# A change to a kernel

A Trainium2 kernel in raw Bass. Each change is traced through the code before it is run; then its result is given, and at the end why.

## The inputs

From the reference program:

~~~python
kernel_name = 'mk_seq_postln_d2_jaxref_r4_35d30b'
~~~

The reference program's inputs, by name, type and shape:

~~~text
L0_attn_hidden_states: float32 [2, 1024, 512]
L0_attn_W_in: float32 [512, 2096]
L0_attn_conv_w: float32 [1056, 4]
L0_attn_conv_b: float32 [1056]
L0_attn_A_log: float32 [16]
L0_attn_D_skip: float32 [16]
L0_attn_dt_bias: float32 [16]
L0_attn_norm_w: float32 [1024]
L0_attn_W_out: float32 [1024, 512]
L0_ffn_weight: float32 [512, 512]
L0_ffn_scale: float32 [512]
L1_attn_w_y: float32 [512, 512]
L1_attn_b_y: float32 [512]
L1_attn_w_x: float32 [512, 512]
L1_attn_b_x: float32 [512]
L1_attn_conv_w: float32 [4, 512]
L1_attn_conv_b: float32 [512]
L1_attn_a_param: float32 [512]
L1_attn_w_ig: float32 [512, 512]
L1_attn_b_ig: float32 [512]
L1_attn_w_ag: float32 [512, 512]
L1_attn_b_ag: float32 [512]
L1_attn_w_out: float32 [512, 512]
L1_attn_b_out: float32 [512]
L1_ffn_gate_w: int32 [2048, 512]
L1_ffn_gate_scale: float32 [2048]
L1_ffn_up_w: int32 [2048, 512]
L1_ffn_up_scale: float32 [2048]
L1_ffn_down_w: int32 [512, 2048]
L1_ffn_down_scale: float32 [512]
~~~

## The kernel

This version passes the check below. Parts that the changes do not touch are left out, as marked.

~~~python
from contextlib import ExitStack
import concourse.bass as bass
from concourse import mybir
P = 128
D = 512
KD = D // P
F32 = mybir.dt.float32
F32R = mybir.dt.float32r
I32 = mybir.dt.int32
ACT = mybir.ActivationFunctionType
ALU = mybir.AluOpType
EPS = 1e-5
# ... lines 13 to 34 left out
        self.sem, self.value = sem, value
    def wait(self, eng, count):
        eng.wait_ge(self.sem, self.value + count)
class Order:
    def __init__(self, eng, sem):
        self.eng, self.sem, self.count = eng, sem, 0
    def __call__(self, ins):
        self.after(self.mark(ins))
    def mark(self, ins):
        self.count += 1
        ins.then_inc(self.sem, 1)
# ... lines 46 to 48 left out
def wait(eng, sem, value):
    if not isinstance(value, int) or value > 0:
        eng.wait_ge(sem, value)
def inverse_root(pool, order, v, powers, out):
    order(pool.tensor_tensor(v, v, powers[:, 0:1].broadcast_to(v.shape), ALU.add))
    return pool.tensor_tensor(out, v, powers[:, 1:2].broadcast_to(v.shape), ALU.pow)
def mamba2(nc, signals, psum, ident, powers, x_in, x_turned, x_out, da_d, c_d, w_x, w_bc, w_gate, w_out, conv, head_terms, d_skip, norm_w, fill, space, following):
    T = 256
    B = 2
    C = T // P
    NT = x_in.shape[0] // (B * C)
    NS = NT * B
    DI = w_x.shape[1]
    M = DI // P
    H = head_terms.shape[0]
    HD = DI // H
    N = 16
    G = 2
    HG = H // G
    R = 2
    Q = 4
    HQ = H // Q
# ... lines 71 to 73 left out
    def sem(name):
        return signals("a_" + name)
    sb = Sbuf(nc, *space)
# ... lines 77 to 87 left out
    L = [sb(f"a_L{j}", [P, H, P], F32) for j in range(C)]
    xdt = sb("a_xdt", [P, C, DI], F32)
    S = sb("a_S", [P, B, G, HQ * HD], F32)
    tmp = sb("a_tmp", [P, G, HQ * HD], F32)
    ex = sb("a_ex", [P, G, T], F32)
    scan_end = sb.at
    wo = (sb("a_woh", [P, M, D], F32R), sb("a_wol", [P, M, D], F32R))
# ... lines 95 to 98 left out
    stage = [sb_y(f"a_stage{i}", [P, 2 * D], F32) for i in range(4)]
    sg = sb("a_sg", [P, M, T], F32)
    xs.append(sb("a_xs1", [P, M, T], F32))
    xr = sb("a_xr", [P, C, D], F32)
# ... lines 103 to 110 left out
    hold = sb("a_hold", [P, 1], F32)
    stats = sb("a_stats", [P, C, 6], F32)
    mv = sb("a_mv", [P, C, 4], F32)
# ... lines 114 to 125 left out
    by_head = slice(Z0, Z0 + H)
# ... lines 127 to 135 left out
    ps_o = (ps_m, psum[:, 6])
# ... lines 137 to 139 left out
    s_x, s_xr, s_st = ([sem(f"{n}{j}") for j in range(C)] for n in ("x", "xr", "st"))
# ... lines 141 to 145 left out
        sem(n) for n in ("xp", "pre", "acc", "xc", "xs", "halo", "xtr", "xdt", "dx"))
# ... lines 147 to 152 left out
        sem(n) for n in ("ya", "yg", "yh", "sq", "yl", "tree", "ssqp", "rv", "rs"))
    s_op, s_res, s_var, s_std, s_done = (sem(n) for n in ("op", "res", "var", "std", "done"))
    s_dve, s_pool, s_act = sem("dve_order"), sem("pool_order"), sem("act_order")
    pieces = [(w_bc.rearrange("(k p) n -> p k n", p=P), wb[0], wb[1], KD, None)]
    for w_dram, w in ((w_x, wx), (w_gate, wg)):
        for p in range(4):
            own = slice(2 * p * P, (2 * p + 2) * P)
            pieces.append((w_dram.rearrange("(k p) n -> p k n", p=P)[:, :, own], w[0][:, :, own], w[1][:, :, own], KD, None))
# ... lines 161 to 165 left out
    def staged(i):
        w, n = pieces[i][1], pieces[i][3]
        if n is None:
            return following[i - NW][0]
        return stage[i % 4][:, 0:n * w.shape[2]].rearrange("p (a n) -> p a n", a=n)
    def chunk(dram, s, j):
        return dram[s % B * NT * C + s // B * C + j]
    def heads(q):
        return slice(q * HQ, (q + 1) * HQ)
    def cols(j):
        return slice(j * P, (j + 1) * P)
    def rows(r):
        return slice(r * 64, (r + 1) * 64)
    def ks(j):
        return slice(j * KD // C, (j + 1) * KD // C)
    def sync(sp, following_stage):
        def load_x(s):
            for j in range(C):
                wait(sp, s_xl, C * (s - 1) + j + 1)
                sp.dma_start(xf[:, ks(j), :], x_turned[s % B * NT + s // B, :, ks(j), :]).then_inc(s_x[j], 16)
# ... lines 186 to 195 left out
        def residual(s):
            for j in range(C):
                wait(sp, s_st[j], 16 * s)
                sp.dma_start(xr[:, j, :], chunk(x_in, s, j)).then_inc(s_xr[j], 16)
        def store(s):
            for j in range(C):
                sp.wait_ge(s_done, C * s + j + 1)
                sp.dma_start(chunk(x_out, s, j), xr[:, j, :]).then_inc(s_st[j], 16)
# ... lines 204 to 248 left out
        for j in range(C):
            sp.wait_ge(s_st[j], 16 * NS)
    def gpsimd(pool, following_stage):
        order = Order(pool, s_pool)
# ... lines 253 to 267 left out
        for r in range(R):
            own = mask[rows(r)]
            pool.affine_select(out=own, in_=own, compare_op=ALU.is_ge, fill=0.0, base=0,
                               pattern=[[-N, HQ]], channel_multiplier=1).then_inc(s_const, 1)
            pool.wait_ge(s_const, 12 + HQ + 2 * r)
            pool.affine_select(out=own, in_=own, compare_op=ALU.is_ge, fill=0.0, base=N - 1,
                               pattern=[[N, HQ]], channel_multiplier=-1).then_inc(s_const, 1)
        pool.wait_ge(s_const, 15 + HQ)
        def tree(n):
            j = n % C
            sq = sg[:, :, cols(j)]
            pool.wait_ge(s_sq, n + 1)
            order(pool.tensor_tensor(sq[:, 0:4], sq[:, 0:4], sq[:, 4:8], ALU.add))
            order(pool.tensor_tensor(sq[:, 0:2], sq[:, 0:2], sq[:, 2:4], ALU.add))
            pool.tensor_tensor(sq[:, 0], sq[:, 0], sq[:, 1], ALU.add).then_inc(s_tree, 1)
# ... lines 283 to 286 left out
        def norm(n):
            j = n % C
            pool.wait_ge(s_var, n + 1)
            order(inverse_root(pool, order, mv[:, j, 1:2], powers, mv[:, j, 2:3]))
            order(pool.tensor_tensor(mv[:, j, 3:4], mv[:, j, 0:1], powers[:, 3:4], ALU.mult))
            pool.tensor_tensor(mv[:, j, 3:4], mv[:, j, 3:4], mv[:, j, 2:3], ALU.mult).then_inc(s_std, 1)
# ... lines 293 to 322 left out
    def scalar(act, following_stage):
        order = Order(act, s_act)
        def high_piece(i):
            _, hi, _, _, m = pieces[i]
            act.wait_ge(s_stage[i % 4], 16 * (i // 4 + 1))
            if m is None:
# ... lines 329 to 361 left out
        def high_y(n):
# ... lines 363 to 367 left out
            act.activation(ygh[j], xs[s % 2][:, :, cols(j)], ACT.Copy).then_inc(s_yh, 1)
        def square(n):
            s, j = n // C, n % C
            act.activation(sg[:, :, cols(j)], xs[s % 2][:, :, cols(j)], ACT.Square, scale=DI ** -0.5).then_inc(s_sq, 1)
# ... lines 372 to 379 left out
        def silu(s, q):
            act.wait_ge(s_xc, M * s + 2 * q + 2)
            own = xs[s % 2][:, 2 * q:2 * q + 2, :]
            act.activation(own, own, ACT.Silu).then_inc(s_xs, 1)
        def tokens(s, q):
# ... lines 385 to 388 left out
            for j in range(C):
                for i in range(HQ):
                    h = q * HQ + i
                    ins = act.activation(xdt[:, j, h * HD:(h + 1) * HD], ps_t[:, q % 2, 2 * j + i // 2, i % 2 * HD:(i % 2 + 1) * HD],
                                         ACT.Copy, scale=dt[:, j, h:h + 1])
            ins.then_inc(s_xdt, 1)
        def skip(s, q):
            act.wait_ge(s_xtr, 4 * s + q + 1)
            for m in (2 * q, 2 * q + 1):
                ins = act.activation(xs[s % 2][:, m, :], xs[s % 2][:, m, :], ACT.Copy, scale=dsk[:, m:m + 1])
            ins.then_inc(s_dx, 1)
# ... lines 400 to 403 left out
        def own_heads(n):
            act.wait_ge(s_stp, n + 1)
            wait(act, s_su, G * n)
            for i in range(HQ):
                ins = act.activation(tmp.rearrange("p g (h d) -> p g h d", h=HQ)[:, :, i, :],
                                     ps_m.rearrange("p (g h d) -> p g h d", g=G, h=HQ)[:, :, i, :], ACT.Copy, scale=mask[:, i:i + 1])
            ins.then_inc(s_stm, 1)
        def normalize(n):
            j = n % C
            act.wait_ge(s_std, n + 1)
            act.activation(xr[:, j, :], xr[:, j, :], ACT.Identity, bias=mv[:, j, 3:4], scale=mv[:, j, 2:3]).then_inc(s_done, 1)
# ... lines 415 to 494 left out
    def vector(dve, following_stage):
        order = Order(dve, s_dve)
        scanned = {}
        def low_piece(i):
            _, hi, lo, _, m = pieces[i]
            dve.wait_ge(s_whi, i + 1)
            if m is None:
                dve.tensor_tensor(lo, staged(i), hi.bitcast(F32), ALU.subtract).then_inc(s_wlo, 1)
            else:
                for k in range(2):
                    ins = dve.scalar_tensor_tensor(out=lo[:, k, :], in0=staged(i)[:, k, :], scalar=nrm[:, m + k:m + k + 1],
                                                   in1=hi[:, k, :].bitcast(F32), op0=ALU.mult, op1=ALU.subtract)
                ins.then_inc(s_wlo, 1)
        def taps(dst, src, vec, done):
            for k in range(3):
                ins = dve.scalar_tensor_tensor(out=dst, in0=src[:, k:k + T], scalar=vec[:, k:k + 1], in1=dst, op0=ALU.mult, op1=ALU.add)
                if k < 2:
                    order(ins)
            ins.then_inc(done, 1)
        def turn(s):
            for j in range(C):
                dve.wait_ge(s_xh, C * s + j + 1)
                dve.tensor_tensor(xtl[:, ks(j), :], xf[:, ks(j), :], xth[:, ks(j), :].bitcast(F32), ALU.subtract).then_inc(s_xl, 1)
# ... lines 518 to 525 left out
        def mean_sq(n):
            j = n % C
            dve.wait_ge(s_sp, n + 1)
            dve.tensor_scalar(rs[:, j, 0:1], ps_q[:, j:j + 1], EPS, None, ALU.add).then_inc(s_rv, 1)
        def residual(n):
# ... lines 531 to 535 left out
            dve.scalar_tensor_tensor(out=out, in0=ps_o[j], scalar=rs[:, j, 1:2], in1=out, op0=ALU.mult, op1=ALU.add).then_inc(s_res, 1)
            dve.wait_ge(s_res, n + 1)
            order(dve.bn_stats(stats[:, j, :], out))
            dve.memset(hold, 0.0)
            dve.bn_aggr(mv[:, j, 0:2], stats[:, j, :]).then_inc(s_var, 1)
        def normalize(n):
            j = n % C
            out = xr[:, j, :]
            dve.wait_ge(s_std, n + 1)
            dve.tensor_scalar(out, out, mv[:, j, 0:1], mv[:, j, 2:3], ALU.subtract, ALU.mult).then_inc(s_done, 1)
        def conv_pair(s, p):
# ... lines 547 to 550 left out
            for k in range(3):
                for m in pair:
# ... lines 553 to 557 left out
                    ins = dve.scalar_tensor_tensor(out=out, in0=xpre[:, m, k:k + T], scalar=cvec[:, m, k:k + 1], in1=out,
                                                   op0=ALU.mult, op1=ALU.add)
                    if k < 2:
                        tapped[m] = order.mark(ins)
                    else:
                        ins.then_inc(s_xc, 1)
        def cumulate(s):
            dve.wait_ge(s_exd, 16 * G * HG * (s + 1))
            for g in range(G):
                for j in range(C):
                    last = order.mark(dve.tensor_tensor_scan(ex[:, g, cols(j)], ex[:, g, cols(j)], zero.broadcast_to([P, P]), 1.0, ALU.mult, ALU.add))
# ... lines 569 to 572 left out
            dve.tensor_tensor(ex, ex, exc.unsqueeze(1).broadcast_to([P, G, T]), ALU.mult).then_inc(s_ex, 1)
        def scan(n, half):
            s, j = n // C, n % C
            if half == 0:
                dve.wait_ge(s_L[j], 16 * s + 16)
                order(dve.memset(L[j][:, :, 0:1], 0.0))
            for q in (2 * half, 2 * half + 1):
                own = L[j][:, heads(q), :].rearrange("p h t -> p (h t)")
                scanned[j] = order.mark(dve.tensor_tensor_scan(own, own, ident4.rearrange("p h t -> p (h t)"), 0.0, ALU.mult, ALU.add))
        def weigh(n):
# ... lines 583 to 586 left out
            dve.tensor_tensor(bw[:, j], btok[:, j, :].unsqueeze(1).broadcast_to([P, H, N]),
                              L[j][:, :, P - 1:P].broadcast_to([P, H, N]), ALU.mult).then_inc(s_bw, 1)
        def mix(n, r):
# ... lines 590 to 592 left out
            own = L[j].rearrange("p (g r h) t -> p g r (h t)", g=G, r=R)[:, :, r, :].rearrange("p g (h t) -> p g h t", h=HQ)
            dve.tensor_tensor(own, own, gs[:, j, :].unsqueeze(1).unsqueeze(1).broadcast_to([P, G, HQ, P]), ALU.mult).then_inc(s_mx, 1)
        def update(n):
# ... lines 596 to 599 left out
            for g in range(G):
                dve.scalar_tensor_tensor(out=S[:, b, g, :], in0=S[:, b, g, :], scalar=et[:, g, j:j + 1], in1=tmp[:, g, :],
                                         op0=ALU.mult, op1=ALU.add).then_inc(s_su, 1)
        def output(n, r):
# ... lines 604 to 606 left out
            own = xs[s % 2].rearrange("p (g r m) t -> p g r m t", g=G, r=R)[:, :, r, :, cols(j)]
            dve.tensor_tensor(own, ps_y[:, r].rearrange("p (g m) t -> p g m t", g=G), own, ALU.add).then_inc(s_ya, 1)
        def gating(n):
            s, j = n // C, n % C
            own = xs[s % 2][:, :, cols(j)]
            dve.wait_ge(s_ya, R * (n + 1))
            dve.wait_ge(s_sg, 4 * (s + 1))
            dve.tensor_tensor(own, own, sg[:, :, cols(j)], ALU.mult).then_inc(s_yg, 1)
        def low(n):
# ... lines 616 to 618 left out
            dve.tensor_tensor(ygl[j], xs[s % 2][:, :, cols(j)], ygh[j].bitcast(F32), ALU.subtract).then_inc(s_yl, 1)
# ... lines 620 to 626 left out
        dve.tensor_scalar(nega, nega, -1.0, None, ALU.mult).then_inc(s_prep, 1)
# ... lines 628 to 705 left out
    def tensor(pe, following_stage):
# ... lines 707 to 712 left out
        def bc(s):
            pe.wait_ge(s_xl, C * s + C)
            wait(pe, s_stm, C * (s - 1) + 1)
            wait(pe, s_res, C * (s - 2) + 1)
            three(ps_m[:, 0:T], lambda i, k: wb[i][:, k, :], lambda c, k: x[c][:, k, :], 0, KD, KD).then_inc(s_bp, 1)
        def turn_steps(s):
            pe.wait_ge(s_dt, s + 1)
            wait(pe, s_gs, s)
            for j in range(C):
                last = pe.transpose(ps_f[:, 256 + j * H:256 + (j + 1) * H], steps[:, cols(j)], ident[by_head, by_head])
            last.then_inc(s_zt, 1)
        def gram(s):
            pe.wait_ge(s_cs, s + 1)
            pe.wait_ge(s_rdt, s + 1)
            for j in range(C):
                pe.transpose(ps_f[:, j * N:(j + 1) * N], bcs[0:N, cols(j)], ident[0:N, 0:N])
            for j in range(C):
                last = pe.matmul(ps_f[:, 256 + j * P:256 + (j + 1) * P], bcs[0:N, cols(j)], cs[:, cols(j)], start=True, stop=True)
            last.then_inc(s_gp, 1)
        def out_proj(n, half):
            s, j = n // C, n % C
            y = (ygh[j], ygl[j])
            if half == 0:
# ... lines 736 to 742 left out
            last = three(ps_o[j], lambda i, k: y[i][:, k, :], lambda c, k: wo[c][:, k, :], 4 * half, 4 * half + 4, M)
            if half:
                last.then_inc(s_op, 1)
        def sum_sq(n):
# ... lines 747 to 750 left out
            pe.matmul(ps_q[:, j:j + 1], sg[:, 0, cols(j)], ones, start=True, stop=True).then_inc(s_sp, 1)
        def x_proj(s, p):
# ... lines 753 to 758 left out
            for half in range(2):
                m = 2 * p + half
                last = three(ps_r[:, p % 2, half, :], lambda i, k: wx[i][:, k, m * P:(m + 1) * P], lambda c, k: x[c][:, k, :], 0, KD, KD)
            last.then_inc(s_xp, 1)
        def x_turn(s, q):
            pe.wait_ge(s_xs, 4 * s + q + 1)
            wait(pe, s_xdt, 4 * s + q - 2 + 1)
            for j in range(C):
                for i in range(2):
                    last = pe.transpose(ps_t[:, q % 2, 2 * j + i, :], xs[s % 2][:, 2 * q + i, cols(j)], ident)
# ... lines 769 to 779 left out
        def state(n):
# ... lines 781 to 783 left out
            if j == 0:
                wait(pe, s_res, C * (s - 1) + 1)
# ... lines 786 to 797 left out
        def scan_out(n):
# ... lines 799 to 804 left out
            wait(pe, s_res, C * s)
            for i in range(2):
                for g in range(G):
                    for r in range(R):
                        last = pe.matmul(ps_y[:, r, 2 * g + i, :], S[rows(r), b, g, i * P:(i + 1) * P], ex[rows(r), g, cols(j)],
# ... lines 810 to 872 left out
    last = {"transposes": (s_xdt, 4 * NS), "projections": (s_sg, 4 * NS), "residual": (s_res, C * NS), "mean_sq": (s_rv, C * NS),
            "gate": (s_gate, 4 * NS), "output": (s_op, C * NS), "low_output": (s_yl, C * (NS - 1)),
            "again": {"small": Again(s_small, 64), "late": Again(s_L[0], 16 * NS), "down": Again(s_L[1], 16 * NS),
                      "x": [Again(s_stage[i], 16 * len(range(i, len(pieces), 4))) for i in range(4)],
                      "st": [Again(s_st[j], 16 * NS) for j in range(C)], "r": [Again(s_xr[j], 16 * NS) for j in range(C)]}}
    split = [(s_wlo, NW + 1 + i) for i in range(len(following))]
    return (sync, gpsimd, scalar, vector, tensor), last, split, (scan_at, scan_end, sb.end, at_xf, at_xs)
def bounded_rg_lru(nc, signals, psum, ident, powers, x_in, x_out, scale, vectors, b_out, W, split, last, spaces, room, ahead):
    T = 256
    B = 2
    C = T // P
    NT = x_in.shape[0] // (B * C)
    NS = B * NT
    M = KD
# ... lines 887 to 889 left out
    def sem(name):
        return signals("c_" + name)
    sb, sb_early, sb_tokens, sb_main = (Sbuf(nc, *space) for space in spaces)
    xb = [None, None]
    room["slot0"] = sb_early.at
    xb[0] = sb_early("c_xb0", [P, C, D], F32)
    room["ob"] = sb_early.at
    ob = sb_early("c_ob", [P, C, D], F32)
# ... lines 898 to 905 left out
    xb[1] = sb("c_xb1", [P, C, D], F32)
    room["scl"] = sb.at
    scl = sb("c_scl", [P, D], F32)
# ... lines 909 to 911 left out
    hold = sb("c_hold", [P, 1], F32)
    stats = sb("c_stats", [P, C, 6], F32)
    mv = sb("c_mv", [P, C, 4], F32)
# ... lines 915 to 931 left out
    xb.append(sb_main("c_xb2", [P, C, D], F32))
    bo = sb_main("c_bo", [P, D], F32)
# ... lines 934 to 936 left out
    ps_o = psum[:, 2:4]
# ... lines 938 to 941 left out
    s_st = [sem(f"st{j}") for j in range(C)]
# ... lines 943 to 946 left out
        sem(n) for n in ("xb", "pre", "edge", "acc", "conv", "cvh", "cvl"))
    s_yp, s_y, s_ig, s_ag, s_gx, s_ga, s_a, s_a2, s_gc, s_one, s_mu, s_hchain = (
        sem(n) for n in ("yp", "y", "ig", "ag", "gx", "ga", "a", "a2", "gc", "one", "mu", "hchain"))
    s_hy, s_hyh, s_hyl, s_bo, s_out, s_res, s_var, s_std, s_ln = (
        sem(n) for n in ("hy", "hyh", "hyl", "bo", "out", "res", "var", "std", "ln"))
    s_dve, s_pool = sem("dve_order"), sem("pool_order")
    def chunk(dram, s, j):
        return dram[s % B * NT * C + s // B * C + j]
    def cols(j):
        return slice(j * P, (j + 1) * P)
# ... lines 957 to 960 left out
    def sync(sp):
        def load_x(s):
            for j in range(C):
                wait(sp, s_ln, C * (s - SLOTS) + j + 1)
                sp.dma_start(slot(s)[:, j, :], chunk(x_in, s, j)).then_inc(s_x[s % SLOTS][j], 16)
        def store(s):
            for j in range(C):
                sp.wait_ge(s_ln, C * s + j + 1)
                sp.dma_start(chunk(x_out, s, j), finished(s)[:, j, :]).then_inc(s_st[j], 16)
# ... lines 970 to 972 left out
        def main(following_stage):
# ... lines 974 to 991 left out
            for j in range(C):
                sp.wait_ge(s_st[j], 16 * NS)
        return {"load_x": load_x, "constants": constants, "main": main}
    def gpsimd(pool):
        order = Order(pool, s_pool)
# ... lines 997 to 999 left out
        def bound(s):
# ... lines 1001 to 1004 left out
            order(pool.tensor_scalar(f, nm, TINY, None, ALU.add))
            order(pool.tensor_tensor(f, f, powers[:, 3:4].broadcast_to([P, C]), ALU.pow))
            pool.wait_ge(s_th, s + 1)
            order(pool.tensor_tensor(f, f, th, ALU.mult))
            order(pool.tensor_tensor(g, f, nrm, ALU.mult))
            order(pool.tensor_scalar(g, g, TINY, None, ALU.max))
            order(pool.tensor_tensor(g, g, powers[:, 3:4].broadcast_to([P, C]), ALU.pow))
            order(pool.tensor_scalar(g, g, LIMIT, 1.0, ALU.mult, ALU.min))
            pool.tensor_tensor(f, f, g, ALU.mult).then_inc(s_f, 1)
# ... lines 1014 to 1017 left out
        def norm(s):
            for j in range(C):
                pool.wait_ge(s_var, C * s + j + 1)
                inverse_root(pool, order, mv[:, j, 1:2], powers, mv[:, j, 2:3]).then_inc(s_std, 1)
        def out_bias(s):
            for j in range(C):
                pool.wait_ge(s_xt, C * s + j + 1)
                pool.tensor_tensor(slot(s)[:, j, :], slot(s)[:, j, :], bo, ALU.add).then_inc(s_bo, 1)
# ... lines 1026 to 1034 left out
        def main(following_stage):
# ... lines 1036 to 1038 left out
            for s in range(NS):
# ... lines 1040 to 1046 left out
                pool.tensor_tensor(gx, gx, cv, ALU.mult).then_inc(s_gc, 1)
# ... lines 1048 to 1056 left out
    def scalar(act):
        def turn_in(s):
            if s == 0:
                act.wait_ge(*last["low_output"])
            for j in range(C):
                act.wait_ge(s_bt, C * s + j + 1)
                act.activation(bxh[:, :, cols(j)], ps_t[:, j], ACT.Copy).then_inc(s_bh, 1)
        def square(s):
            for j in range(C):
                act.wait_ge(s_ob, C * s + j + 1)
                act.activation(ps_o[:, j, :], ob[:, j, :], ACT.Square, accum_out=ssq[:, j:j + 1]).then_inc(s_ssq, 1)
# ... lines 1068 to 1070 left out
        def turn(s):
            for j in range(C):
                act.wait_ge(s_xt, C * s + j + 1)
                act.activation(xth[:, :, cols(j)], ps_t[:, j], ACT.Copy).then_inc(s_xh, 1)
# ... lines 1075 to 1150 left out
    def vector(dve):
        order = Order(dve, s_dve)
        def turn_in(s):
            for j in range(C):
                dve.wait_ge(s_bh, C * s + j + 1)
                dve.tensor_tensor(bxl[:, :, cols(j)], ps_t[:, j], bxh[:, :, cols(j)].bitcast(F32), ALU.subtract).then_inc(s_bl, 1)
        def scaled(s):
            if s == 0:
                dve.wait_ge(s_small, 32)
            for j in range(C):
                dve.wait_ge(s_bm, C * s + j + 1)
                wait(dve, s_st[j], 16 * (s - SLOTS + 1))
                dve.tensor_tensor(ob[:, j, :], ps_o[:, j, :], scl, ALU.mult).then_inc(s_ob, 1)
        def bounded(s):
            dve.wait_ge(s_f, s + 1)
            for j in range(C):
                own = slot(s)[:, j, :]
                dve.wait_ge(s_x[s % SLOTS][j], 16 * (s // SLOTS + 1))
                order(dve.scalar_tensor_tensor(out=own, in0=ob[:, j, :], scalar=f[:, j:j + 1], in1=own, op0=ALU.mult, op1=ALU.add))
                order(dve.bn_stats(bstats[:, j, :], own))
                dve.memset(hold, 0.0)
                dve.bn_aggr(bmv[:, j, 0:2], bstats[:, j, :]).then_inc(s_bvar, 1)
        def bounded_out(s):
            for j in range(C):
                own = slot(s)[:, j, :]
                dve.wait_ge(s_bstd, C * s + j + 1)
                dve.tensor_scalar(own, own, bmv[:, j, 0:1], bmv[:, j, 2:3], ALU.subtract, ALU.mult).then_inc(s_bln, 1)
        def turn(s):
            for j in range(C):
                dve.wait_ge(s_xh, C * s + j + 1)
                dve.tensor_tensor(xtl[:, :, cols(j)], ps_t[:, j], xth[:, :, cols(j)].bitcast(F32), ALU.subtract).then_inc(s_xl, 1)
        def convolve(s):
            dve.wait_ge(s_edge, 2 * s + 1)
            dve.wait_ge(s_acc, M * s + M)
            for k in range(3):
                for m in range(M):
                    ins = dve.scalar_tensor_tensor(out=cv[:, m, :], in0=xpre[:, m, k:k + T], scalar=vec[:, W0 + k, m:m + 1],
                                                   in1=cv[:, m, :], op0=ALU.mult, op1=ALU.add)
                if k < 2:
                    order(ins)
            ins.then_inc(s_conv, 1)
        def low_conv(s):
            dve.wait_ge(s_cvh, s + 1)
            dve.tensor_tensor(cvl, cv, cvh.bitcast(F32), ALU.subtract).then_inc(s_cvl, 1)
        def squared(s):
            dve.wait_ge(s_a, M * s + M)
            own = slice(1, T) if s < B else slice(0, T)
            if s < B:
                dve.wait_ge(s_one, s + 1)
            dve.tensor_tensor(mu[:, :, own], a[:, :, own], a[:, :, own], ALU.mult).then_inc(s_a2, 1)
        def recur(s):
# ... lines 1202 to 1204 left out
            dve.tensor_tensor(gx, gx, mu, ALU.mult).then_inc(s_hchain, 1)
            dve.wait_ge(s_hchain, s + 1)
            for m in range(M):
                ins = dve.tensor_tensor_scan(hs[:, m, :], a[:, m, :], gx[:, m, :], hlast[:, b, m, :], ALU.mult, ALU.add)
            order(ins)
            order(dve.tensor_copy(hlast[:, b], hs[:, :, T - 1:T]))
            dve.wait_ge(s_y, M * s + M)
            dve.tensor_tensor(hs, hs, y, ALU.mult).then_inc(s_hy, 1)
        def low_hy(s):
            dve.wait_ge(s_hyh, s + 1)
            dve.tensor_tensor(hyl, hs, hyh.bitcast(F32), ALU.subtract).then_inc(s_hyl, 1)
        def norm(s):
            for j in range(C):
# ... lines 1218 to 1220 left out
                dve.tensor_tensor(out, ps_o[:, j, :], out, ALU.add).then_inc(s_res, 1)
                dve.wait_ge(s_res, C * s + j + 1)
                order(dve.bn_stats(stats[:, j, :], out))
                dve.memset(hold, 0.0)
                dve.bn_aggr(mv[:, j, 0:2], stats[:, j, :]).then_inc(s_var, 1)
        def norm_out(s):
            for j in range(C):
                out = slot(s)[:, j, :]
                dve.wait_ge(s_std, C * s + j + 1)
                dve.tensor_scalar(finished(s)[:, j, :], out, mv[:, j, 0:1], mv[:, j, 2:3], ALU.subtract, ALU.mult).then_inc(s_ln, 1)
        z = vec[:, AP, :]
        e, u, l, one, q, k8 = (spt[:, i, :] for i in range(6))
        def softplus(part):
            if part == 0:
                dve.wait_ge(s_small, 32)
                dve.scalar_tensor_tensor(out=e, in0=z, scalar=-1.0, in1=z, op0=ALU.mult, op1=ALU.min).then_inc(s_sp, 1)
                dve.wait_ge(s_sp_act, 1)
                dve.tensor_scalar(u, e, 1.0, None, ALU.add).then_inc(s_sp, 1)
                dve.wait_ge(s_sp, 2)
                order(dve.tensor_scalar(one, u, 1.0, None, ALU.is_equal))
            else:
                dve.wait_ge(s_sp_act, 2)
                order(dve.scalar_tensor_tensor(out=q, in0=u, scalar=-1.0, in1=one, op0=ALU.add, op1=ALU.add))
                order(dve.reciprocal(q, q))
                order(dve.tensor_tensor(q, q, l, ALU.mult))
                order(dve.tensor_tensor(q, q, one, ALU.add))
                order(dve.tensor_tensor(q, q, e, ALU.mult))
                order(dve.scalar_tensor_tensor(out=q, in0=z, scalar=0.0, in1=q, op0=ALU.max, op1=ALU.add))
                dve.tensor_scalar(k8, q, -8.0, None, ALU.mult).then_inc(s_sp, 1)
# ... lines 1250 to 1292 left out
    def tensor(pe):
# ... lines 1294 to 1303 left out
        def tokens(ps_x, xh, xl, w, j):
            i = 0
            for k in range(KD):
                for x, wp in ((xh, w[0]), (xh, w[1]), (xl, w[0])):
                    done = pe.matmul(ps_x, x[:, k, cols(j)], wp[:, k, :], start=i == 0, stop=i == 3 * KD - 1)
                    i += 1
            return done
        def bounded(s):
# ... lines 1312 to 1314 left out
            for j in range(C):
                pe.wait_ge(s_bl, C * s + j + 1)
                wait(pe, s_res, C * (s - 3) + j + 1)
                tokens(ps_o[:, j, :], bxh, bxl, W["b"], j).then_inc(s_bm, 1)
# ... lines 1319 to 1325 left out
        def project(ps_x, w, xh, xl, free, arrived, low=None, between=None):
            for q in range(2):
# ... lines 1328 to 1330 left out
                for m in (2 * q, 2 * q + 1):
                    i = 0
                    for wp, x in ((w[0], xh), (w[1], xh), (w[0], xl)):
                        if x is xl and low:
# ... lines 1335 to 1340 left out
        def output(s):
# ... lines 1342 to 1344 left out
            for j in range(C):
                pe.wait_ge(s_ssq, min(C * (s + 2) + j + 1, C * NS))
                tokens(ps_o[:, j, :], hyh, hyl, W["out"], j).then_inc(s_out, 1)
# ... lines 1348 to 1376 left out
                if s + 2 < NS:
                    turn_in(s + 2)
            for m in range(EARLY):
                following_stage["gate_up"](0, m)
            output(NS - 1)
        return {"turn_in": turn_in, "project": bounded, "turn": turn, "main": main}
    uses = {"bounded": (s_bm, C * NS), "x": (s_xb, 2 * NS), "y": (s_yp, 2 * NS), "ig": (s_ig, 2 * NS), "out": (s_out, C * NS),
            "scaled": (s_ob, C * NS), "bounded_out": (s_bln, C * NS), "low_tokens": (s_xl, C * NS), "recurred": (s_hy, NS),
            "bias": (s_bo, C * NS), "gate_a": s_ga, "gate_x": s_gx, "n_gate": M * (NS - 1), "residual": s_res, "n_residual": C * (NS - 1),
            "stored": s_st, "n_stored": 16, "steps": NS, "order": (s_dve, s_pool)}
    return (sync, gpsimd, scalar, vector, tensor), uses
ZERO_POINT = 128.0
def ffn_codes(nc, gate_wt, up_wt):
    half = gate_wt.shape[1] // 2
    start = SBUF_END - 4 * KD * 2 * half
    sb = Sbuf(nc, start, SBUF_END)
    up = sb("d_wu_early_codes", [P, KD, half], I32)
    gate = sb("d_wg_early_codes", [P, KD, half], I32)
    transfers = []
    for k in range(KD):
        transfers.append((gate[:, k, :], gate_wt[k * P:(k + 1) * P, 0:half]))
        transfers.append((up[:, k, :], up_wt[k * P:(k + 1) * P, 0:half]))
    return (start, up, gate, 16 * len(transfers)), transfers
def gated_ffn(nc, signals, psum, ident, powers, x_in, x_out, gate_wt, up_wt, down_wt, gate_scale, up_scale, down_scale, codes, s_codes,
              room, last, early):
    T = 512
    CHUNKS = (0, 2, 1, 3)
    NT = len(CHUNKS)
    C = T // P
    FF = gate_wt.shape[1]
    M = FF // P
    half_ff = FF // 2
    def sem(name):
        return signals("d_" + name)
    def at(name, offset, shape, dtype):
        return Sbuf(nc, offset, SBUF_END)(name, shape, dtype)
    xth = at("d_xth", room["bounded"], [P, KD, T], F32R)
    xtl = at("d_xtl", room["bounded"] + 4 * KD * T, [P, KD, T], F32R)
    wg_late = at("d_wg_late", room["x"], [P, KD, half_ff], F32R)
    wg_late_codes = at("d_wg_late_codes", room["x"], [P, KD, half_ff], I32)
    hh = at("d_hh", room["y"], [P, M, T], F32R)
    hl = at("d_hl", room["scan"], [P, M, T], F32R)
    wd = at("d_wd", room["main"], [P, M, D], F32R)
    wd_codes = at("d_wd_codes", room["main"], [P, M, D], I32)
    wu_late = [at("d_wu_late0", room["mu"], [P, KD - 1, half_ff], F32R), at("d_wu_late1", room["xtl"], [P, 1, half_ff], F32R)]
    wu_late_codes = [at("d_wu_late_codes0", room["mu"], [P, KD - 1, half_ff], I32),
                     at("d_wu_late_codes1", room["xtl"], [P, 1, half_ff], I32)]
    xin = at("d_xin", room["bxh"], [P, C, D], F32)
    sg = at("d_sg", room["ob"], [P, 2, T], F32)
    h32 = at("d_h32", room["xth"], [P, 2, T], F32)
    r = at("d_r", room["slot0"], [P, 2, D], F32)
    tmp = at("d_tmp", room["slot1"], [P, 2, D], F32)
    dsb = at("d_dsb", room["scl"], [P, D], F32)
    sb = Sbuf(nc, room["end"], codes[0])
    gs = sb("d_gs", [P, M], F32)
    us = sb("d_us", [P, M], F32)
# ... lines 1433 to 1438 stand in the diff
    ps_t = psum[:, 0:2].rearrange("p c (k t) -> p c k t", k=KD)
    ps_o = psum[:, 2:4]
    ps_g = psum[:, 4:6]
    ps_u = psum[:, 6:8]
    s_small, s_late, s_down, s_x, s_st, s_r = (last["again"][n] for n in ("small", "late", "down", "x", "st", "r"))
    s_prep, s_prep_down = sem("prep"), sem("prep_down")
    s_xt, s_xh, s_xl = sem("xt"), sem("xh"), sem("xl")
# ... lines 1446 to 1451 stand in the diff
        if m < M // 2:
            pieces.append([(wg_early[:, :, own], codes[2][:, :, own])])
            pieces.append([(wu_early[:, :, own], codes[1][:, :, own])])
        else:
            pieces.append([(wg_late[:, :, own], wg_late_codes[:, :, own])])
            pieces.append([(w[:, :, own], c[:, :, own]) for w, c in zip(wu_late, wu_late_codes)])
    for m in range(0, M, 2):
        pieces.append([(wd[:, m:m + 2, :], wd_codes[:, m:m + 2, :])])
    def columns(m):
        return slice(m % (M // 2) * P, (m % (M // 2) + 1) * P)
    def gate_cols(k, m):
        return (wg_early if m < M // 2 else wg_late)[:, k, columns(m)]
    def up_cols(k, m):
        if m < M // 2:
            return wu_early[:, k, columns(m)]
        return wu_late[k // (KD - 1)][:, k % (KD - 1), columns(m)]
    def chunk(dram, i, c):
        return dram[CHUNKS[i] * C + c]
    def cols(c):
        return slice(c * P, (c + 1) * P)
    def sync(sp):
        def small():
            sp.dma_start(gs, gate_scale).then_inc(s_small.sem, 16)
            sp.dma_start(us, up_scale).then_inc(s_small.sem, 16)
            sp.wait_ge(*last["scaled"])
            sp.dma_start(dsb, down_scale.partition_broadcast(P)).then_inc(s_small.sem, 16)
        def load_x(i):
            if i == 0:
                sp.wait_ge(*last["bounded"])
            for c in range(C):
                wait(sp, s_xt, C * (i - 1) + c + 1)
                sp.dma_start(xin[:, c, :], chunk(x_in, i, c)).then_inc(s_x[c].sem, 16)
        def gate_codes():
            sp.wait_ge(*last["x"])
            for k in range(KD):
                sp.dma_start(wg_late_codes[:, k, :], gate_wt[k * P:(k + 1) * P, half_ff:FF]).then_inc(s_late.sem, 16)
        def up_codes():
            for j in range(len(last["stored"])):
                sp.wait_ge(last["stored"][j], last["n_stored"] * (last["steps"] - 1))
            sp.wait_ge(*last["y"])
            sp.wait_ge(*last["bias"])
            sp.wait_ge(*last["recurred"])
            for k in range(KD):
                sp.dma_start(wu_late_codes[k // (KD - 1)][:, k % (KD - 1), :],
                             up_wt[k * P:(k + 1) * P, half_ff:FF]).then_inc(s_late.sem, 16)
        def down_codes():
            sp.wait_ge(*last["out"])
            for k in range(KD):
                own = slice(k * M // KD, (k + 1) * M // KD)
                sp.dma_start(wd_codes[:, own, :], down_wt.rearrange("(m p) n -> p m n", p=P)[:, own, :]).then_inc(s_down.sem, 16)
        def load_r(i, c):
            n = 2 * i + c // 2
            if n:
                s_st[c % 2].wait(sp, 16 * n)
            sp.dma_start(r[:, c % 2, :], chunk(x_in, i, c)).then_inc(s_r[c % 2].sem, 16)
        def main():
            for i in range(NT):
                if i + 1 < NT:
                    load_x(i + 1)
                if i:
                    load_r(i, 0)
# ... lines 1513 to 1523 stand in the diff
        order = Order(pool, s_pool)
        def low(i, m):
            pool.wait_ge(s_hh, M * i + m + 1)
            pool.tensor_tensor(hl[:, m, :], h32[:, m % 2, :], hh[:, m, :].bitcast(F32), ALU.subtract).then_inc(s_hl, 1)
        def norm(i, c):
            pool.wait_ge(s_var, C * i + c + 1)
            inverse_root(pool, order, mv[:, c % 2, 1:2], powers, mv[:, c % 2, 2:3]).then_inc(s_std, 1)
        def main():
            for i in range(NT):
                for m in range(0 if i else early, M):
                    low(i, m)
                for c in range(C):
                    norm(i, c)
        return {"low": low, "main": main}
    def scalar(act):
        def front(i, parts):
            for c in parts:
                act.wait_ge(s_xt, C * i + c + 1)
                act.activation(xth[:, :, cols(c)], ps_t[:, c % 2], ACT.Copy).then_inc(s_xh, 1)
        def gate(i, m):
            if i == 0 and m == 0:
                s_small.wait(act, 48)
            act.wait_ge(s_g, M * i + m + 1)
            wait(act, s_h, M * i + m - 1)
            act.activation(sg[:, m % 2, :], ps_g[:, m % 2, :], ACT.Silu, scale=gs[:, m:m + 1]).then_inc(s_sg, 1)
        def high(i, m):
            act.wait_ge(s_h, M * i + m + 1)
            act.activation(hh[:, m, :], h32[:, m % 2, :], ACT.Copy).then_inc(s_hh, 1)
        def main():
            for i in range(NT):
                begin = 0 if i else early
                for m in range(begin, M):
                    gate(i, m)
                    if m > begin:
                        high(i, m - 1)
                high(i, M - 1)
                if i + 1 < NT:
                    front(i + 1, (0, 1))
                    front(i + 1, (2, 3))
        return {"front": front, "gate": gate, "high": high, "main": main}
    def vector(dve):
        order = Order(dve, s_dve)
        def convert(n):
            if n < M // 2:
                dve.wait_ge(s_codes, codes[3])
            elif n < M:
                s_late.wait(dve, 32 * KD)
            else:
                s_down.wait(dve, 16 * KD)
            for dst, src in pieces[n]:
                ins = dve.tensor_scalar(dst, src, -ZERO_POINT, None, ALU.add)
            ins.then_inc(s_prep if n < M else s_prep_down, 1)
        def front(i, parts):
            for c in parts:
                dve.wait_ge(s_xh, C * i + c + 1)
                dve.tensor_tensor(xtl[:, :, cols(c)], ps_t[:, c % 2], xth[:, :, cols(c)].bitcast(F32), ALU.subtract).then_inc(s_xl, 1)
        def product(i, m):
            dve.wait_ge(s_sg, M * i + m + 1)
            dve.wait_ge(s_u, M * i + m + 1)
            wait(dve, s_hl, M * i + m - 1)
            dve.scalar_tensor_tensor(out=h32[:, m % 2, :], in0=ps_u[:, m % 2, :], scalar=us[:, m:m + 1],
                                     in1=sg[:, m % 2, :], op0=ALU.mult, op1=ALU.mult).then_inc(s_h, 1)
        def result(i, c):
            y = r[:, c % 2, :]
            dve.wait_ge(s_dn, C * i + c + 1)
            order(dve.tensor_tensor(tmp[:, c % 2, :], ps_o[:, c % 2, :], dsb, ALU.mult))
            s_r[c % 2].wait(dve, 16 * (2 * i + c // 2 + 1))
            dve.tensor_tensor(y, y, tmp[:, c % 2, :], ALU.add).then_inc(s_res, 1)
            dve.wait_ge(s_res, C * i + c + 1)
            order(dve.bn_stats(stats[:, c % 2, :], y))
            dve.memset(hold, 0.0)
# ... lines 1595 to 1600 stand in the diff
                    if i == 0 and 5 <= m < 9:
                        convert(2 * m - 2)
                        convert(2 * m - 1)
                    if i == 0 and m >= 11:
                        for n in {11: (0, 1), 12: (2, 3), 13: (4, 5), 14: (6,), 15: (7,)}[m]:
                            convert(M + n)
                    product(i, m)
                if i + 1 < NT:
                    front(i + 1, range(C))
                if i == 0:
# ... lines 1611 to 1617 stand in the diff
            for c in parts:
                s_x[c].wait(pe, 16 * (i + 1))
                wait(pe, s_xl, C * i + c - 1)
                for k in range(KD):
                    done = pe.transpose(ps_t[:, c % 2, k, :], xin[:, c, k * P:(k + 1) * P], ident)
                done.then_inc(s_xt, 1)
        def gate_up(i, m):
            if i == 0 and m % 2 == 0:
                pe.wait_ge(s_prep, m + 2)
            if m == 0:
                pe.wait_ge(s_xl, C * i + C)
            for out, w, done, used, before in ((ps_g, gate_cols, s_g, s_sg, "gate_a"), (ps_u, up_cols, s_u, s_h, "gate_x")):
                if i == 0 and m < 2:
                    pe.wait_ge(last[before], last["n_gate"] + 2 * m + 2)
                else:
                    pe.wait_ge(used, M * i + m - 1)
                for k in range(KD):
                    for x in (xth, xtl):
                        ins = pe.matmul(out[:, m % 2, :], w(k, m), x[:, k, :],
                                        start=(k == 0 and x is xth), stop=(k == KD - 1 and x is xtl))
                ins.then_inc(done, 1)
        def down(i, c):
            if i == 0 and c < 2:
                pe.wait_ge(last["residual"], last["n_residual"] + c + 1)
            else:
                pe.wait_ge(s_res, C * i + c - 1)
            for m in range(M):
                if c == 0:
                    pe.wait_ge(s_hl, M * i + m + 1)
                for h in (hh, hl):
# ... lines 1648 to 1653 stand in the diff
                    gate_up(i, m)
                    if m == M - 2 and i + 1 < NT:
                        front(i + 1, (0, 1))
                if i == 0:
                    pe.wait_ge(s_prep_down, len(pieces) - M)
                down(i, 0)
# ... lines 1660 to 1666 stand in the diff
    pool.memset(ident, 0.0).then_inc(done, 1)
    pool.wait_ge(done, 1)
    pool.affine_select(out=ident, in_=ident, compare_op=ALU.not_equal, fill=1.0, base=0,
                       pattern=[[-1, P]], channel_multiplier=1).then_inc(done, 1)
def build(nc, x, out, d):
    between = [nc.dram_tensor(f"tokens{i}", x.shape, F32, kind="Internal").ap() for i in range(2)]
    signals = Signals(nc)
    decays = nc.dram_tensor("decays", [8, 2, 16, P], F32, kind="Internal").ap()
    readouts = nc.dram_tensor("readouts", [8, 16, 2 * P], F32, kind="Internal").ap()
    codes, transfers = ffn_codes(nc, d["gate_w"], d["up_w"])
    s_codes = nc.alloc_semaphore(name="d_codes")
    with ExitStack() as ctx:
        psum = ctx.enter_context(nc.psum_tensor("banks", [P, 8, D], F32))[:]
        shared = Sbuf(nc, SBUF_START, SBUF_END)
        ident, powers = shared("ident", [P, P], F32), shared("powers", [P, 4], F32)
        place, W, split, room = Sbuf(nc, shared.at, SBUF_END), {}, [], {}
        scan_at = shared.at + 4 * (2 * KD * (2 * 2 * D + P) + 2 * KD * 2 * P + 2 * D + 8 * (2 * P + 3) + 8 * 2 * P)
        late = Sbuf(nc, scan_at, SBUF_END)
        for n, name in (("b", "weight"), ("x", "w_in1"), ("y", "w_y"), ("ag", "w_ag"), ("ig", "w_ig"), ("out", "w_out1")):
            own = late if n in ("ig", "out") else place
            room[{"b": "bounded"}.get(n, n)] = own.at
            hi = own(f"c_w{n}h", [P, KD, D], F32R)
            raw = Sbuf(nc, own.at, SBUF_END)(f"c_w{n}raw", [P, KD, D], F32)
            W[n] = hi, own(f"c_w{n}l", [P, KD, D], F32R)
            split.append((raw, d[name].rearrange("(k p) n -> p k n", p=P), *W[n]))
        first, last, parts, ends = mamba2(nc, signals, psum, ident, powers, x, d["x_turned"], between[0], decays, readouts, d["w_x"], d["w_bc"], d["w_gate"],
                                          d["w_out0"], d["conv0"], d["head_terms"], d["D_skip"], d["norm_w"], fill_identity,
                                          (shared.at, SBUF_END), split)
        assert ends[0] == scan_at and place.at <= scan_at and late.at <= ends[1]
        room["scan"] = scan_at
        second, last_second = bounded_rg_lru(nc, signals, psum, ident, powers, between[0], between[1], d["scale"], d["vectors"], d["b_out"], W,
                                dict(zip(W, parts)), last, ((place.at, ends[3]), (ends[3], ends[4]), (ends[4], scan_at), (ends[1], codes[0])), room,
                                [(dst, src, s_codes) for dst, src in transfers])
        third = gated_ffn(nc, signals, psum, ident, powers, between[1], out, d["gate_w"], d["up_w"], d["down_w"], d["gate_scale"],
                          d["up_scale"], d["down_scale"], codes, s_codes, room, {**last_second, "again": last["again"]}, EARLY)
        block = ctx.enter_context(nc.Block())
        @block.sync
        def _(sp):
            recurrence, ffn = second[0](sp), third[0](sp)
            first[0](sp, recurrence)
            recurrence["main"](ffn)
            ffn["main"]()
        @block.gpsimd
        def _(pool):
            recurrence, ffn = second[1](pool), third[1](pool)
            first[1](pool, recurrence)
            recurrence["main"](ffn)
            ffn["main"]()
        @block.scalar
        def _(act):
            recurrence, ffn = second[2](act), third[2](act)
            first[2](act, recurrence)
            recurrence["main"](ffn)
            ffn["main"]()
        @block.vector
        def _(dve):
# ... lines 1723 to 1732 left out
def kernel(**inputs):
# ... lines 1734 to 1744 left out
    dram("x", x.reshape(-1, P, D))
# ... lines 1746 to 1748 left out
    gap = np.zeros((D, 32 - n), w_in.dtype)
    dram("w_gate", w_in[:, :di])
    dram("w_x", w_in[:, di:2 * di])
    dram("w_bc", np.concatenate([w_in[:, 2 * di:2 * di + n], gap, w_in[:, 2 * di + n:2 * di + 2 * n], gap,
                                 w_in[:, 2 * di + 2 * n:], np.zeros((D, P - 64 - h), w_in.dtype)], axis=1))
# ... lines 1754 to 1777 left out
~~~

## The check

Each version is built for the chip and then run in the instruction-level simulator with its race detector on. The run must end, and the outputs must be finite and agree with the reference within bounds. A version can fail by a data race, a semaphore race, a deadlock, NaN or inf, wrong values, a read of memory that it has not written, or a refusal by the build. The simulator fills memory that was never written with NaN and refuses most reads of bytes that still belong to an earlier tile.

## Change 1, to the kernel above

~~~diff
--- before.py
+++ after.py
@@ -1433,6 +1433,7 @@
     hold = sb("d_hold", [P, 1], F32)
     stats = sb("d_stats", [P, 2, 6], F32)
     mv = sb("d_mv", [P, 2, 4], F32)
+    half_stats = sb("d_half_stats", [P, 2, 6], F32)
     sb_early = Sbuf(nc, codes[0], SBUF_END)
     wu_early = sb_early("d_wu_early", [P, KD, half_ff], F32R)
     wg_early = sb_early("d_wg_early", [P, KD, half_ff], F32R)
@@ -1446,6 +1447,9 @@
     s_g, s_u, s_sg, s_h, s_hh, s_hl = (sem(n) for n in ("g", "u", "sg", "h", "hh", "hl"))
     s_dn, s_res, s_var, s_std, s_ln = (sem(n) for n in ("dn", "res", "var", "std", "ln"))
     s_dve, s_pool = sem("dve_order"), sem("pool_order")
+    s_half, s_half_res = sem("half"), sem("half_res")
+    def half_cols(half):
+        return slice(half * D // 2, (half + 1) * D // 2)
     pieces = []
     for m in range(0, M, 2):
         own = slice(m % (M // 2) * P, (m % (M // 2) + 2) * P)
@@ -1513,11 +1517,16 @@
                     load_r(i, 1)
                 for c in range(C):
                     sp.wait_ge(s_ln, C * i + c + 1)
-                    sp.dma_start(chunk(x_out, i, c), r[:, c % 2, :]).then_inc(s_st[c % 2].sem, 16)
+                    if (i, c) == (NT - 1, C - 1):
+                        for half in range(2):
+                            sp.wait_ge(s_ln, C * i + c + 1 + half)
+                            sp.dma_start(chunk(x_out, i, c)[:, half_cols(half)], r[:, c % 2, half_cols(half)]).then_inc(s_st[half].sem, 16)
+                    else:
+                        sp.dma_start(chunk(x_out, i, c), r[:, c % 2, :]).then_inc(s_st[c % 2].sem, 16)
                     if c + 2 < C:
                         load_r(i, c + 2)
-            for j in range(2):
-                s_st[j].wait(sp, 16 * NT * C // 2)
+            s_st[0].wait(sp, 16 * (NT * C // 2 + 1))
+            s_st[1].wait(sp, 16 * NT * C // 2)
         return {"small": small, "load_x": load_x, "gate_codes": gate_codes, "up_codes": up_codes, "down_codes": down_codes,
                 "load_r": load_r, "main": main}
     def gpsimd(pool):
@@ -1595,6 +1604,22 @@
             dve.bn_aggr(mv[:, c % 2, 0:2], stats[:, c % 2, :]).then_inc(s_var, 1)
             dve.wait_ge(s_std, C * i + c + 1)
             dve.tensor_scalar(y, y, mv[:, c % 2, 0:1], mv[:, c % 2, 2:3], ALU.subtract, ALU.mult).then_inc(s_ln, 1)
+        def result_by_halves(i, c):
+            y = r[:, c % 2, :]
+            for half in range(2):
+                own = half_cols(half)
+                dve.wait_ge(s_half, half + 1)
+                order(dve.tensor_tensor(tmp[:, half, 0:D // 2], ps_o[:, half, 0:D // 2], dsb[:, own], ALU.mult))
+                s_r[c % 2].wait(dve, 16 * (2 * i + c // 2 + 1))
+                dve.tensor_tensor(y[:, own], y[:, own], tmp[:, half, 0:D // 2], ALU.add).then_inc(s_half_res, 1)
+                dve.wait_ge(s_half_res, half + 1)
+                order(dve.bn_stats(half_stats[:, half, :], y[:, own]))
+            dve.memset(hold, 0.0)
+            dve.bn_aggr(mv[:, c % 2, 0:2], half_stats).then_inc(s_var, 1)
+            dve.wait_ge(s_std, C * i + c + 1)
+            for half in range(2):
+                dve.tensor_scalar(y[:, half_cols(half)], y[:, half_cols(half)], mv[:, c % 2, 0:1], mv[:, c % 2, 2:3],
+                                  ALU.subtract, ALU.mult).then_inc(s_ln, 1)
         def main():
             for i in range(NT):
                 for m in range(0 if i else early, M):
@@ -1611,7 +1636,10 @@
                     for j in range(len(last["stored"])):
                         dve.wait_ge(last["stored"][j], last["n_stored"] * last["steps"])
                 for c in range(C):
-                    result(i, c)
+                    if (i, c) == (NT - 1, C - 1):
+                        result_by_halves(i, c)
+                    else:
+                        result(i, c)
         return {"convert": convert, "front": front, "product": product, "main": main}
     def tensor(pe):
         def front(i, parts):
@@ -1648,6 +1676,14 @@
                     ins = pe.matmul(ps_o[:, c % 2, :], h[:, m, cols(c)], wd[:, m, :],
                                     start=(m == 0 and h is hh), stop=(m == M - 1 and h is hl))
             ins.then_inc(s_dn, 1)
+        def down_by_halves(i, c):
+            for half in range(2):
+                pe.wait_ge(s_res, C * i + c - 1 + half)
+                for m in range(M):
+                    for h in (hh, hl):
+                        ins = pe.matmul(ps_o[:, half, 0:D // 2], h[:, m, cols(c)], wd[:, m, half_cols(half)],
+                                        start=(m == 0 and h is hh), stop=(m == M - 1 and h is hl))
+                ins.then_inc(s_half, 1)
         def main():
             for i in range(NT):
                 for m in range(0 if i else early, M):
@@ -1660,7 +1696,10 @@
                 if i + 1 < NT:
                     front(i + 1, (2, 3))
                 for c in range(1, C):
-                    down(i, c)
+                    if (i, c) == (NT - 1, C - 1):
+                        down_by_halves(i, c)
+                    else:
+                        down(i, c)
         return {"front": front, "gate_up": gate_up, "main": main}
     return sync, gpsimd, scalar, vector, tensor
 def fill_identity(pool, ident, done):
~~~

### Trace

1. Hunks in order.
 - Allocation: `half_stats`, [P, 2, 6] F32, after `d_mv`, 48 bytes per partition.
 - Names: semaphores `s_half`, `s_half_res`; `half_cols(0)` = 0:256, `half_cols(1)` = 256:512.
 - Sync: the store of (NT-1, C-1) becomes two stores, waiting on `s_ln` and incrementing `s_st[half]`; the final waits change.
 - Vector: new `result_by_halves`, touching `tmp`, `ps_o`, `r`, `half_stats`, `mv`, `hold`, `s_half_res`, `s_var`, `s_ln`.
 - Vector main: calls it for the last chunk only.
 - Tensor: new `down_by_halves`, writing `ps_o[:, half, 0:256]`, waiting on `s_res`, incrementing `s_half`.
 - Tensor main: calls it for the last chunk only.

2. Constants. `CHUNKS` has four entries, so NT = 4; T = 512 gives C = 4. The special chunk is i = 3, c = 3. `psum` is [P, 8, 512] F32, so each index of axis 1 is one 2 KiB bank, and `ps_o = psum[:, 2:4]` is bank 2 at index 0 and bank 3 at index 1.

3. Allocation. The growth is 48 bytes per partition, and the total below `codes[0]` cannot be formed from the printed lines. Each half of `half_stats` is written by `order(dve.bn_stats(half_stats[:, half, :], y[:, own]))` before `bn_aggr` reads it, and `order` waits for each. No unwritten read arises.

4. Sync. Does the pair of stores meet the right `s_ln` counts? Before the last chunk, results give `s_ln` = 15. The two `tensor_scalar` instructions give 16 and 17. The stores wait for 12 + 3 + 1 + 0 = 16 and then 17. Half 0 reads columns 0:256, half 1 columns 256:512, each after its own normalization. Both increments come from one engine in order, so each count has one meaning.

5. Store counts. Even chunks put 2 stores per i on `s_st[0]`, hence 8, and the half-0 store makes 9: the wait is 16 * (8 + 1). `s_st[1]` gets 7 from odd chunks plus the half-1 store, 8 in all: the wait is 16 * 8. Both are totals of everything issued on those semaphores by this stage. No `load_r` follows the last chunk. This closes.

6. Vector, inside `result_by_halves(3, 3)`. `s_half` is waited at 1 and 2, matching two increments by TensorE. `s_r[1]` is waited at 16 * (6 + 1 + 1) = 128, the eighth load into slot 1. `y[:, own]` is written, `s_half_res` incremented and waited at 1 and then 2 before `bn_stats` reads it. `tmp[:, 0]` was last read by the add of `result(3, 2)`, which is waited through `s_res`; `tmp[:, 1]` likewise through `result(3, 1)`. `bn_aggr` raises `s_var` to 16, which `norm(3, 3)` awaits as 12 + 3 + 1, and `s_std` 16 is awaited before normalizing. The vector side is consistent with itself. Each reading `tensor_tensor` takes one PSUM input, which the Trainium skill's PSUM page permits.

7. Tensor, the waits before the halves. In `down(i, c)` the output is `ps_o[:, c % 2, :]` and the wait is `s_res` >= C*i + c - 1. For c = 3 that is 14 and bank 3. `result` increments `s_res` once per chunk: (3, 0) gives 13, (3, 1) gives 14, (3, 2) gives 15. Bank 3 was last read by `result(3, 1)`, so 14 is the release of bank 3. Bank 2 was last read by `result(3, 2)`, so its release is 15.

8. The new code: `pe.wait_ge(s_res, C * i + c - 1 + half)` then matmuls to `ps_o[:, half, 0:D // 2]`.
 - half 0: wait for 14, write bank 2.
 - half 1: wait for 15, write bank 3.
 Does 14 protect bank 2? The reader of bank 2 is `tensor_tensor(tmp[:, c % 2, :], ps_o[:, c % 2, :], dsb, ALU.mult)` in `result(3, 2)`, which starts only after `s_dn` >= 15, that is after `down(3, 2)` ends. Its completion is shown by `s_dve` and then by `s_res` = 15. TensorE waits for neither before half 0. The counts are the wrong way round: half 0 gets the release of bank 3, half 1 gets the release of bank 2.

9. Does another line order them? Between `down(3, 2)` and half 0 on the tensor queue there is only the 14 wait. `s_hl` is waited only for c == 0 and does not concern this read. `down(3, 2)` itself waits for 12 + 2 - 1 = 13. The increment to 14 comes before the vector queue even reaches `result(3, 2)`, so it says nothing about that read. Nothing orders the first half-0 matmul with the read.

10. Overlap in practice. When `down(3, 2)` finishes, the vector engine may start reading bank 2 and TensorE may start writing it at the same time, with `s_res` = 14 commonly long reached. The same bytes, columns 0:256 on all 128 partitions, are involved. The Trainium skill's PSUM page states that a TensorE write and a VectorE access of one bank and quadrant at once are a collision, and the first matmul also has `start=True`, which overwrites what chunk 2 still needs. The half-1 wait of 15 is safe for bank 3, only later than required.

11. Weighing. Storing, statistics and semaphore totals close. No cycle appears: `s_res` 14 and 15 are both produced before the last chunk and do not depend on `s_half`. The deciding fault is the unordered write of bank 2 by half 0 against the read in `result(3, 2)`. Wrong values in chunk (3, 2) could follow, but the race detector is expected to meet the unordered pair first. The forecast is a data race on PSUM.

Verdict before the run: it fails with a data race (chance of passing: 3 in 100).

### Result

The version failed with a data race.

~~~text
PsumBankConflict: PSUM bank conflict (core 0): DVE READ(banks) and the earlier PE WRITE(banks) both use PSUM bank 2, partitions 0-31, and nothing orders them: the earlier instruction is PE instruction #6278 and engine DVE is only synchronized with PE instructions through #6272.
Prior Instruction I-13693 :  PE Matmult out=[dt.float32@banks_set+1024:[[4096, 128], [1, 256]]] in=[dt.float32r@d_wd_165_set+1024:[[8192, 128], [1, 256]], dt.float32r@d_hl_164_set+1408:[[8192, 128], [1, 128]]] start_tensor_calc=False stop_tensor_calc=False tile_size=(128, 128) tile_position=(0, 0) 
Current Instruction I-6460 : DVE TensorTensor wait:S[d_dn]>=15 out=[dt.float32@d_tmp_175_set:[[1024, 128], [1, 512]]] in=[dt.float32@banks_set+1024:[[4096, 128], [1, 512]], dt.float32@d_dsb_176_set:[[512, 128], [1, 512]]] op=AluOpType.mult  update:S[d_dve_order]++1
~~~

## Trying a fix

Steps 8 to 10 found it. The message's bank 2 is half 0's output: PE #6278 is its sixth matmul, `hl` at 1408 (m = 2, c = 3); DVE's read, `S[d_dn]>=15`, is `result(3, 2)`. Each half needs the bank its `s_res` count releases: 3, then 2.

~~~diff
--- before.py
+++ after.py
@@ -1610,5 +1610,5 @@
                 own = half_cols(half)
                 dve.wait_ge(s_half, half + 1)
-                order(dve.tensor_tensor(tmp[:, half, 0:D // 2], ps_o[:, half, 0:D // 2], dsb[:, own], ALU.mult))
+                order(dve.tensor_tensor(tmp[:, half, 0:D // 2], ps_o[:, (c + half) % 2, 0:D // 2], dsb[:, own], ALU.mult))
                 s_r[c % 2].wait(dve, 16 * (2 * i + c // 2 + 1))
                 dve.tensor_tensor(y[:, own], y[:, own], tmp[:, half, 0:D // 2], ALU.add).then_inc(s_half_res, 1)
@@ -1682,5 +1682,5 @@
                 for m in range(M):
                     for h in (hh, hl):
-                        ins = pe.matmul(ps_o[:, half, 0:D // 2], h[:, m, cols(c)], wd[:, m, half_cols(half)],
+                        ins = pe.matmul(ps_o[:, (c + half) % 2, 0:D // 2], h[:, m, cols(c)], wd[:, m, half_cols(half)],
                                         start=(m == 0 and h is hh), stop=(m == M - 1 and h is hl))
                 ins.then_inc(s_half, 1)
~~~

With c = 3, half 0 writes bank 3 after `s_res` 14 and half 1 writes bank 2 after 15; each count follows the last read of its bank. The vector side reads the same index, so values keep their columns. No count or allocation changes. The remaining risk is a fault that the first stop hid, such as `bn_aggr` over `half_stats` or the split stores; their counts close as printed, so a pass is likely. Chance of passing: 91 in 100.

The patched version passed the check.

The run confirms that each half now goes to the bank its `s_res` count releases, and that the split stores and `bn_aggr` over `half_stats` pass the check; the patched version was not run on a chip. The patch cures the fault: it adds no wait and gives up no part of the change, and half 0 may still be computed while `result(3, 2)` reads bank 2. The two edits were tested together.

## Why change 1 failed

A wait count frees only the bank whose last reader it follows. Before the change, `down(i, c)` kept the two together: its wait for C * i + c - 1 follows the result of chunk c - 2, which read the same `ps_o[:, c % 2, :]`. For half 0 the change kept that count, 14, but replaced the index `c % 2`, which is 1, by `half`, which is 0.

A chip would be exposed too: the PSUM page of the Trainium skill says a TensorE write and a VectorE access of one bank and quadrant at once raise `PSUM_COLLISION`.

The trace in hindsight. Steps 7 and 8 decided it, and they hold; step 9 rightly looked for another line that orders the pair and found none. The space sum in step 3 rested on left-out lines; no refusal by the build was reported, and the patched version keeps that allocation. The store counts of step 5, 9 and 8, stand unchanged there.

To carry over. When a change alters which of several reused buffers a write goes to, check that the count waited for before the write, or some other order, comes after the last read of the very buffer that the write now names. A later count than needed is safe too, if it is reached without the work behind the wait, as the wait for 15 was for bank 3.
